# A change to a kernel

A Trainium2 kernel in raw Bass. Each change is traced through the code before it is run; then its result is given, and at the end why.

## The inputs

From the reference program:

~~~python
kernel_name = 'mk_recurrent_d2_jaxref_r8_d492d1'
~~~

The reference program's inputs, by name, type and shape:

~~~text
L0_attn_x: float32 [16, 256, 128]
L0_attn_A: float32 [64, 64]
L0_attn_Bw: float32 [64, 128]
L0_attn_Bb: float32 [64]
L0_attn_Cw: float32 [128, 64]
L0_attn_Cb: float32 [128]
L0_attn_Dw: float32 [128, 128]
L0_attn_Db: float32 [128]
L0_attn_W_ih: float32 [384, 128]
L0_attn_b_ih: float32 [384]
L0_attn_W_hh: float32 [384, 128]
L0_attn_b_hh: float32 [384]
L0_attn_proj_w: float32 [128, 128]
L0_attn_proj_b: float32 [128]
L0_attn_gate_w: float32 [2, 128]
L0_attn_gate_b: float32 [2]
L0_ffn_Wr: float32 [128, 8]
L0_ffn_W1: float32 [8, 128, 512]
L0_ffn_b1: float32 [8, 512]
L0_ffn_W2: float32 [8, 512, 128]
L0_ffn_b2: float32 [8, 128]
L1_attn_wq: float32 [1024, 128]
L1_attn_bq: float32 [1024]
L1_attn_wk: float32 [1024, 128]
L1_attn_bk: float32 [1024]
L1_attn_wv: float32 [1024, 128]
L1_attn_bv: float32 [1024]
L1_attn_wo: float32 [128, 1024]
L1_attn_bo: float32 [128]
L1_ffn_router_w: float32 [160, 128]
L1_ffn_expert_bias: float32 [160]
L1_ffn_w_gate: float32 [160, 64, 128]
L1_ffn_w_down: float32 [160, 128, 64]
L1_ffn_w_gate_shared: float32 [64, 128]
L1_ffn_w_down_shared: float32 [128, 64]
~~~

## The kernel

This version passes the check below. Parts that the changes do not touch are left out, as marked.

~~~python
from contextlib import ExitStack
import numpy as np
import concourse.bass as bass
from concourse import mybir
ALU = mybir.AluOpType
ACT = mybir.ActivationFunctionType
F32 = mybir.dt.float32
BF16 = mybir.dt.bfloat16
I32 = mybir.dt.int32
F32R = mybir.dt.float32r
U8 = mybir.dt.uint8
AX_X = mybir.AxisListType.X
P = 128
B, T = 16, 256
NTOK = B * T
NT = NTOK // P
NG = NTOK // 512
E0, F0 = 8, 512
FC = F0 // P
CAP0 = int(NTOK * 1.25 / E0)
SLOTS0 = 2 * CAP0 * E0
W0 = P + 2
UNITS0 = 2 * CAP0 // 256
STEPS_MOE = UNITS0 * E0 * 4
STEPS_BEFORE = 56
STEPS_ROUTING = 16
STEPS_RESIDENT = 0
EPS = 1e-5
HEADS, HD = 16, 64
PAIRS = HEADS // 2
E1, TOPK1, F1 = 160, 8, 64
SLOT_TILES = -(-(NTOK * TOPK1 // P + E1 // 2) // 8) * 8
SLOTS = SLOT_TILES * P
NBODY = SLOT_TILES // 8
HB = B // 2
class Count:
    def __init__(self, sem):
        self.sem, self.n = sem, 0
    def raised_by(self, ins):
        self.n += 1
        ins.then_inc(self.sem, 1)
        return self.n
def build(nc, x, gin_w, half_w, misc_w, cols, rows, b2, w1, b1, w2,
          attn_w, attn_cols, attn_rows, router, router_row, w_gate, w_down, shared_gate, shared_down,
          jcols, sel_w, iotas, out):
    with ExitStack() as ctx:
        def sb(name, shape, dt=F32):
            return ctx.enter_context(nc.sbuf_tensor(name, shape, dt))
        def bank(name):
            return ctx.enter_context(nc.psum_tensor(name, [P, 512], F32))
        def sem(name):
            return ctx.enter_context(nc.semaphore(name))
        x_tok = sb("x_tok", [P, NT, P])
        xn_buf = sb("xn_buf", [P, NT * W0])
        xn_tok = xn_buf[:, 0:NT * P].rearrange("p (n d) -> p n d", d=P)
        xn_wide = xn_buf[:, :].rearrange("p (n d) -> p n d", d=W0)
        xn0, xn0_ids = xn_wide[:, :, 0:P], xn_wide[:, :, P:W0].bitcast(I32)
        xnT = sb("xnT", [P, NTOK])
        ln_sum = sb("ln_sum", [P, NT])
        ln_mean = sb("ln_mean", [P, NT])
        ln_sq = sb("ln_sq", [P, NT])
        ln_std = sb("ln_std", [P, NT])
        ln_rstd = sb("ln_rstd", [P, NT])
        eps_col = sb("eps_col", [P, 1])
        misc = sb("misc", [P, 612])
        ident, upper, ones = misc[:, 0:128], misc[:, 128:256], misc[:, 256:384]
        dwT, desc, rgT = misc[:, 384:512], misc[:, 512:520], misc[:, 520:530]
        slot_base = misc[:, 530:546]
        spare = misc[:, 546:610]
        gate_bias = misc[:, 610:612]
        rows_sb = sb("rows_sb", [1, 3 * 128 + 10])
        layer0 = ExitStack()
        def sb(name, shape, dt=F32, stack=layer0):
            return stack.enter_context(nc.sbuf_tensor(name, shape, dt))
        ginw = sb("ginw", [P, 4 * 128])
        halfw = sb("halfw", [P, 7 * 128])
        proj_bias = halfw[:, 768:896]
        whr, whz, whn, aT, cwT, projT = (halfw[:, 128 * k:128 * k + 128] for k in range(6))
        cols_sb = sb("cols_sb", [P, 8])
        gin_bias = sb("gin_bias", [P, 4])
        gin = sb("gin", [P, 4, B, T])
        hist_g = sb("hist_g", [P, B, T + 1])
        hist_s = sb("hist_s", [P, B, T + 1])
        b2_sb = sb("b2_sb", [P, E0 * P])
        zeros = sb("zeros", [P, 8 * W0])
        w1_sb = sb("w1_sb", [P, 2, F0])
        w2_sb = sb("w2_sb", [P, 2, FC, P])
        b1_sb = sb("b1_sb", [P, E0 * FC])
        h_sb = sb("h_sb", [P, 2, 256])
        slots0_x = sb("slots0_x", [P, 2, W0])
        slots0_xT = sb("slots0_xT", [P, 256])
        slots0_y = sb("slots0_y", [P, 2, P])
        second = sb("second", [P, NT, P])
        slot_to = sb("slot_to", [P, NT, 2], I32)
        row_ids = sb("row_ids", [P, 2, 2, 2], I32)
# ... lines 96 to 139 left out
        place8 = sb("place8", [P, NT, TOPK1])
        slot = sb("slot", [P, NT, TOPK1], I32)
        w8 = sb("w8", [P, NT, TOPK1])
        top8 = sb("top8", [P, NT, TOPK1])
# ... lines 144 to 161 left out
        bf = small[:, 8 * E1 + 4 * P:].bitcast(BF16)
        upper_b, ones_b, sel_b = bf[:, 0:P], bf[:, P:2 * P], bf[:, 2 * P:2 * P + 63]
        tile_tot, tiles_ahead = bf[0:65, 320:320 + E1], bf[0:65, 320 + E1:320 + E1 + NT]
        chosen = under("chosen", 0, [P, NT, E1], BF16)
        attn_stack = ExitStack()
        def sb(name, shape, dt=F32, stack=attn_stack):
            return stack.enter_context(nc.sbuf_tensor(name, shape, dt))
        xb = sb("xb", [P, 2 * P])
        xr = sb("xr", [P, 2, T], F32R)
        qT = sb("qT", [P, 2, 2, T], F32R)
        kT = sb("kT", [P, 2, 2, T], F32R)
        v_sb = sb("v_sb", [P, 2, 2, P])
        probs = sb("probs", [P, 2, 2, T])
        probsT = sb("probsT", [P, 2, 2, T])
        negmax = xn_buf[:, NT * P + 28:NT * P + 32].rearrange("p (a i) -> p a i", a=2)
        sums = xn_buf[:, NT * P + 32:NT * P + 48].rearrange("p (j i a) -> p j i a", j=4, i=2)
        inverse = xn_buf[:, NT * P + 48:NT * P + 52]
        rsums = top8[:, :, :].rearrange("p n k -> p (n k)").rearrange("p (i a d) -> p i a d", i=2, a=2)
        rsumsT = sb("rsumsT", [P, T])
        ctxT = sb("ctxT", [P, 2 * P])
        attn_stack.close()
        def sb(name, shape, dt=F32):
            return ctx.enter_context(nc.sbuf_tensor(name, shape, dt))
        slots_x = xn_tok[:, 0:16, :].rearrange("p (u h s) d -> p u h (s d)", u=2, h=2)
        slots_xT = sb("slots_xT", [P, 2, 512])
        hid = sb("hid", [P, 2, 512])
        staged = xn_tok[:, 16:32, :].rearrange("p (u h s) d -> p u h (s d)", u=2, h=2)
        own = rows_g[:, 8:16, :].rearrange("p (h s) d -> p h (s d)", h=2)
        slots_y = sb("slots_y", [P, 2, 512])
        ps_rec = [bank("ps_rec0"), bank("ps_rec1")]
        ps_up = [bank("ps_up0"), bank("ps_up1")]
        ps_y = ctx.enter_context(nc.psum_tensor("ps_y", [P, 2, 512], F32))
        ps_t = [bank("ps_t0"), bank("ps_t1")]
        ps_r, ps_n, ps_zv, ps_rows = ps_rec[0], ps_rec[1], ps_t[0], ps_t[1]
        ps_qk, ps_v, ps_s, ps_ctx, ps_o = ps_rec[0], ps_rec[1], ps_up, ps_t[0], ps_t[1]
        x_loaded = [sem(f"x_loaded{c}") for c in range(4)]
        consts_loaded = sem("consts_loaded")
        w1_loaded = [sem("w1_loaded0"), sem("w1_loaded1")]
        w2_loaded = [sem("w2_loaded0"), sem("w2_loaded1")]
        dve_done = sem("dve_done")
        centred = sem("centred")
        squared = sem("squared")
        var_ready = sem("var_ready")
        std_ready = sem("std_ready")
        xn_ready = sem("xn_ready")
        turned = sem("turned")
        xnT_ready = sem("xnT_ready")
        gin_mm = sem("gin_mm")
        gin_act = sem("gin_act")
        gin_dve = sem("gin_dve")
        biases_ready = sem("biases_ready")
        cleared = sem("cleared")
        logits_ready = sem("logits_ready")
        routed0 = sem("routed0")
        exps_ready = sem("exps_ready")
        ranks_ready = sem("ranks_ready")
        zeroed0 = sem("zeroed0")
        row_scaled = sem("row_scaled")
        sil_ready = sem("sil_ready")
        gated = sem("gated")
        scattered0 = [sem("scattered0_even"), sem("scattered0_odd")]
        gathered0 = [sem("rows0_gathered_even"), sem("rows0_gathered_odd")]
        rnn_ready = sem("rnn_ready")
        ssm_ready = sem("ssm_ready")
        r_done = sem("r_done")
        n_done = sem("n_done")
        zv_done = sem("zv_done")
        thr_ready = sem("thr_ready")
        thzv_ready = sem("thzv_ready")
        sumn_ready = sem("sumn_ready")
        cand_ready = sem("cand_ready")
        x0_in = sem("x0_in")
        x0_turned = sem("x0_turned")
        x0T_ready = sem("x0T_ready")
        y0_out = sem("y0_out")
        y0_stored = sem("y0_stored")
        ids_kept = sem("row_ids_kept")
        rows_cleared = sem("rows_cleared")
        rows_sent = sem("rows_sent")
        up_ready = sem("up_ready")
        gelu_ready = sem("gelu_ready")
        down_done = sem("down_done")
        dve_step = sem("dve_step")
        silu_th = sem("silu_th")
        acc_final = sem("acc_final")
        y_ready = sem("y_ready")
        y_scaled = sem("y_scaled")
        y_used = sem("y_used")
        x1_ready = sem("x1_ready")
        stored = sem("stored")
        table_ready = sem("table_ready")
        attn_loaded = sem("attn_loaded")
        gate_loaded = sem("gate_loaded")
        experts_loaded = sem("experts_loaded")
        probs1_mm = sem("probs1_mm")
        probs1_ready = sem("probs1_ready")
        chosen_ready = sem("chosen_ready")
        counts_mm = sem("counts_mm")
        tot_ready = sem("tot_ready")
        place_mm = sem("place_mm")
        offs_ready = sem("offs_ready")
        slots_ready = sem("slots_ready")
        scattered = [sem("scattered_even"), sem("scattered_odd")]
        zeroed = sem("zeroed")
        table_stored = sem("table_stored")
        table_loaded = sem("table_loaded")
        bias_split = sem("bias_split")
        top_found = sem("top_found")
        marked = sem("marked")
        place_read = sem("place_read")
        xb_ready = sem("xb_ready")
        wq_scaled = sem("wq_scaled")
        w_split = sem("w_split")
        xr_high = sem("xr_high")
        xr_ready = sem("xr_ready")
        qk_high = sem("qk_high")
        q_mm = sem("q_mm")
        qk_ready = sem("qk_ready")
        v_mm = sem("v_mm")
        v_ready = sem("v_ready")
        scores_done = sem("scores_done")
        max_ready = sem("max_ready")
        exp_done = sem("exp_done")
        tr_done = sem("tr_done")
        pt_copied = [sem("pt_copied0"), sem("pt_copied1")]
        pv_done = sem("pv_done")
        normed = sem("normed")
        rsums_turned = sem("rsums_turned")
        rsumsT_ready = sem("rsumsT_ready")
        out_done = sem("out_done")
        o_evicted = sem("o_evicted")
        weights_done = sem("weights_done")
        acc1_used = sem("acc1_used")
        own_ready = [sem("own_ready0"), sem("own_ready1")]
        shared_mm = sem("shared_mm")
        shared_ready = sem("shared_ready")
        shared_y = sem("shared_y")
        y1_filled = sem("y1_filled")
        y1_part = sem("y1_part")
        y1_silu = sem("y1_silu")
        y1_done = sem("y1_done")
        gathered = [sem(f"gathered{i}") for i in range(16)]
        x_in = [[sem(f"x_in{h}_{u}") for u in range(2)] for h in range(2)]
        x_turned, xT_ready, up1_done, silu1_done, hT_ready, down1_done, y_out, y_stored = (
            [sem(f"{name}{h}") for h in range(2)] for name in
            ("x_turned", "xT_ready", "up1_done", "silu1_done", "hT_ready",
             "down1_done", "y_out", "y_stored"))
        recip_done = sem("recip_done")
        inverse_done = sem("inverse_done")
        staged_by_pool = [sem("staged_by_pool0"), sem("staged_by_pool1")]
        xs_dram = nc.dram_tensor("xs_dram", (SLOTS, P), F32, kind="Internal").ap()
        ys_dram = nc.dram_tensor("ys_dram", (SLOTS, P), F32, kind="Internal").ap()
        xs0_dram = nc.dram_tensor("xs0_dram", (SLOTS0 + 2 * NTOK, W0), F32, kind="Internal").ap()
        ys0_dram = nc.dram_tensor("ys0_dram", (1 + 2 * NTOK, P), F32, kind="Internal").ap()
        pair_dram = nc.dram_tensor("pair_dram", (4 * P,), U8, kind="Internal").ap()
        par_dram = nc.dram_tensor("par_dram", (4 * P,), F32, kind="Internal").ap()
        words = pair_row[:, :].bitcast(I32)
        def pair_of(engine, reg, s):
            word = engine.snap(reg, min_val=0, max_val=2 ** 31 - 1)
            return nc.s_assert_within((word // 256 ** s) % 128, 0, E1 // 2 - 1,
                                      skip_runtime_bounds_check_because="the table holds pairs")
        block = ctx.enter_context(nc.Block())
        @block.sync
        def _(sp):
            xd = x.rearrange("(n p) d -> p n d", p=P)
            for c in range(4):
                sp.dma_start(x_tok[:, 8 * c:8 * c + 8, :], xd[:, 8 * c:8 * c + 8, :]).then_inc(x_loaded[c], 16)
            sp.wait_ge(cleared, 1)
            for c in range(4):
                sp.wait_ge(x_loaded[c], 16)
            sp.wait_ge(consts_loaded, 16 * 7)
            with sp.Fori(0, SLOTS0 // 1024) as i:
                sp.dma_start(xs0_dram[bass.ds(i * 1024, 1024), :].rearrange("(p r) d -> p (r d)", p=P), zeros[:, :]) \
                    .then_inc(zeroed0, 16)
            for i in range(2 * NTOK // 1024):
                sp.dma_start(ys0_dram[1 + i * 1024:1025 + i * 1024, :].rearrange("(p r) d -> p (r d)", p=P),
                             zeros[:, 0:1024]).then_inc(rows_cleared, 16)
            with sp.Fori(0, SLOTS // 1024) as i:
                sp.dma_start(xs_dram[bass.ds(i * 1024, 1024), :].rearrange("(p r) d -> p (r d)", p=P), zeros[:, 0:1024]) \
                    .then_inc(zeroed, 16)
            def load_unit(g):
                sp.dma_start(slots0_x[:, :, :], xs0_dram[bass.ds(g * 256, 256), :].rearrange("(s p) d -> p s d", p=P)) \
                    .then_inc(x0_in, 16)
            for k in range(2):
                sp.wait_ge(scattered0[k], 16 * NT)
            load_unit(0)
            with sp.Fori(0, UNITS0 * E0) as g:
                sp.wait_ge(x0_turned, g + 1)
                sp.wait_ge(ids_kept, g + 1)
                load_unit((g + 1) % (UNITS0 * E0))
            sp.wait_ge(y0_stored, 32 * UNITS0 * E0)
            for g in range(NG):
                for k, dst in enumerate((xn_tok, second)):
                    row = 1 + k * NTOK + 512 * g
                    if g:
                        sp.wait_ge(gathered0[k], 16 * g)
                    sp.dma_start(dst[:, 4 * g:4 * g + 4, :],
                                 ys0_dram[row:row + 512, :].rearrange("(n p) d -> p n d", p=P)).then_inc(gathered0[k], 16)
            sp.wait_ge(x0_in, 16 * (UNITS0 * E0 + 1))
            sp.wait_ge(acc_final, NT)
            for dst, src in ((rT, router), (rrow, router_row), (jcol[:, :], jcols), (sel_f, sel_w), (iota[:, :], iotas)):
                sp.dma_start(dst, src).then_inc(consts_loaded, 16)
            sp.wait_ge(y_ready, NG)
            sp.wait_ge(zeroed, 16 * (SLOTS // 1024))
            for dst, src in ((aw[:, :, :], attn_w.rearrange("p (k n) -> p k n", k=4)),
                             (acols[:, :, :], attn_cols.rearrange("p (k n) -> p k n", k=2)),
                             (sg_w[:, :], shared_gate), (sd_w[:, :], shared_down),
                             (arows[:, :], attn_rows.partition_broadcast(P))):
                sp.dma_start(dst, src).then_inc(attn_loaded, 16)
            sp.wait_ge(x1_ready, NG)
            sp.wait_ge(var_ready, 5)
            sp.dma_start(gate1[:, :], w_gate).then_inc(gate_loaded, 16)
            sp.wait_ge(table_ready, 2)
            sp.dma_start(pair_dram.rearrange("(p c) -> p c", p=P), tile_u8[:, :]).then_inc(table_stored, 16)
            sp.dma_start(par_dram.rearrange("(p c) -> p c", p=P), tile_edge[:, :]).then_inc(table_stored, 16)
            sp.wait_ge(table_stored, 32)
            sp.dma_start(pair_row[:, :], pair_dram.rearrange("(a n) -> a n", a=1)).then_inc(table_loaded, 16)
            sp.dma_start(par_row, par_dram.partition_broadcast(P)).then_inc(table_loaded, 16)
            def load_down(c):
                sp.wait_ge(weights_done, (8 * c + 8) * TOPK1)
                for k in (10 * c, E1 // 4 + 10 * c):
                    sp.dma_start(down1[:, k:k + 10, :], w_down[:, k * P:(k + 10) * P].rearrange("p (k n) -> p k n", n=P)) \
                        .then_inc(experts_loaded, 16)
            for c in range(3):
                load_down(c)
            def load_slots(it, h, u):
                sp.dma_start(slots_x[:, u, h, :].rearrange("p (s d) -> p s d", d=P),
                             xs_dram[bass.ds(it * 1024 + h * 512, 512), :].rearrange("(s p) d -> p s d", p=P)) \
                    .then_inc(x_in[h][u], 16)
            def store_rows(it, h):
                sp.wait_ge(y_out[h], it + 2)
                sp.dma_start(ys_dram[bass.ds(it * 1024 + h * 512, 512), :].rearrange("(s p) d -> p s d", p=P),
                             slots_y[:, h, :].rearrange("p (s d) -> p s d", d=P)).then_inc(y_stored[h], 16)
            def expert_turn(it, u, stores=True):
                for h in range(2):
                    sp.wait_ge(x_turned[h], it + 1)
                    load_slots((it + 2) % NBODY, h, u)
                    if stores:
                        store_rows(it - 2, h)
            for k in range(2):
                sp.wait_ge(scattered[k], 16 * NT * TOPK1 // 2)
            for u in range(2):
                for h in range(2):
                    load_slots(u, h, u)
            load_down(3)
            for h in range(2):
                sp.sem_inc(y_stored[h], 16)
            for u in range(2):
                expert_turn(u, u, False)
            with sp.Fori(1, NBODY // 2) as i:
                for u in range(2):
                    expert_turn(i * 2 + u, u)
            for it in (NBODY - 2, NBODY - 1):
                for h in range(2):
                    store_rows(it, h)
            outd = out.rearrange("(n p) d -> p n d", p=P)
            for g in range(NG):
                sp.wait_ge(y1_done, g + 2)
                sp.dma_start(outd[:, 4 * g:4 * g + 4, :], x_tok[:, 4 * g:4 * g + 4, :]).then_inc(stored, 16)
            sp.wait_ge(stored, 16 * NG)
            sp.wait_ge(zeroed, 16 * (SLOTS // 1024))
            for h in range(2):
                for u in range(2):
                    sp.wait_ge(x_in[h][u], 16 * (NBODY // 2 + 1))
                sp.wait_ge(y_stored[h], 16 * (NBODY + 1))
        @block.gpsimd
        def _(pool):
            nc.gpsimd.memset(zeros[:, :], 0.0).then_inc(cleared, 1)
            def load_expert(e):
                pool.dma_start(w1_sb[:, e % 2, :], w1[e]).then_inc(w1_loaded[e % 2], 16)
                pool.dma_start(w2_sb[:, e % 2, :, :], w2[e].rearrange("(c p) d -> p c d", p=P)) \
                    .then_inc(w2_loaded[e % 2], 16)
            load_expert(0)
            load_expert(1)
            pool.wait_ge(xn_ready, 4)
            pool.wait_ge(cleared, 1)
            nc.gpsimd.memset(hist_s[64:128, :, :], 2.0).then_inc(cleared, 1)
            pool.wait_ge(cleared, 2)
            pool.wait_ge(routed0, 3)
            pool.wait_ge(zeroed0, 16 * (SLOTS0 // 1024))
            pool.wait_ge(rnn_ready, STEPS_RESIDENT + 1)
            for n in range(NT):
# ... lines 444 to 451 stand in the diff
                pool.wait_ge(x0_in, 16 * (g + 1))
                nc.gpsimd.tensor_copy(row_ids[:, g % 2, :, :], slots0_x[:, :, P:W0].bitcast(I32)).then_inc(ids_kept, 1)
            pool.wait_ge(rows_cleared, 16 * (2 * NTOK // 1024))
            pool.sem_inc(rows_sent, 1)
            keep_ids(0)
            for g in range(UNITS0 * E0):
                pool.wait_ge(y0_out, g + 2)
                pool.wait_ge(ids_kept, g + 1)
                for c in range(2):
                    k = (g % UNITS0 * 2 + c) // (CAP0 // P)
                    if c:
                        pool.wait_ge(y0_stored, 32 * g + 16)
                    nc.gpsimd.indirect_dma_start(ys0_dram, bass.IndirectOffsetOnAxis(ap=row_ids[:, g % 2, c, k:k + 1], axis=0),
                                                 slots0_y[:, c, :], None).then_inc(y0_stored, 16)
                    if c == 0 and g + 1 < UNITS0 * E0:
                        keep_ids(g + 1)
                pool.wait_ge(y0_stored, 32 * g + 32)
                pool.sem_inc(rows_sent, 1)
                if (g + 1) % UNITS0 == 0 and (g + 1) // UNITS0 + 1 < E0:
                    pool.wait_ge(down_done, 4 * (g + 1))
                    load_expert((g + 1) // UNITS0 + 1)
            for g in range(NG):
                tok = slice(512 * g, 512 * g + 512)
                pool.wait_ge(sil_ready, g // 2 + 1)
                pool.wait_ge(y_used, g + 1)
                nc.gpsimd.tensor_tensor(sil[:, tok], sil[:, tok], s_all[:, tok], ALU.mult).then_inc(gated, 1)
                pool.wait_ge(gated, g + 1)
                nc.gpsimd.tensor_tensor(x_all[:, tok], x_all[:, tok], sil[:, tok], ALU.add).then_inc(x1_ready, 1)
            w_qk = aw[:, 0:2, :].rearrange("p k n -> p (k n)")
            pool.wait_ge(wq_scaled, 3)
            nc.gpsimd.tensor_tensor(w_low[:, :], w_qk, w_qk_high[0].bitcast(F32), ALU.subtract).then_inc(w_split, 1)
            pool.wait_ge(zeroed, 16 * (SLOTS // 1024))
            for n in range(NT):
                pool.wait_ge(slots_ready, n // 8 + 1)
# ... lines 486 to 493 stand in the diff
            def stage(it, h, u, waits=True):
                pool.reg_load(pool_word[h], words[0:1, bass.ds(it * 2 + h, 1)])
                if waits:
                    pool.wait_ge(up1_done[h], it - 1)
                for s in range(4):
                    nc.gpsimd.tensor_copy(staged[:, u, h, P * s:P * s + P],
                                          gate1[:, bass.ds(pair_of(pool, pool_word[h], s) * P, P)]) \
                        .then_inc(staged_by_pool[h], 1)
            for k in range(2):
                pool.wait_ge(scattered[k], 16 * NT * TOPK1 // 2)
            pool.wait_ge(gate_loaded, 16)
            pool.wait_ge(table_loaded, 32)
            for u in range(2):
                for h in range(2):
                    stage(u, h, u, False)
            with pool.Fori(1, NBODY // 2) as i:
                for u in range(2):
                    for h in range(2):
                        stage(i * 2 + u, h, u)
            for h in range(2):
                pool.wait_ge(y_stored[h], 16 * (NBODY + 1))
            for i in range(NT * TOPK1):
                if i < 8:
                    pool.wait_ge(shared_mm, i + 1)
                elif i < 16 and i % 2 == 0:
                    pool.wait_ge(tr_done, 2 * HB * PAIRS + (i - 8) // 2)
                if i >= 16:
                    pool.wait_ge(acc1_used, i - 15)
                    if i % 2 == 0:
                        pool.wait_ge(tr_done, 2 * HB * PAIRS + (i - 16) // 2)
                if i >= 3:
                    pool.wait_ge(gathered[(i - 3) % 16], 16 * ((i - 3) // 16 + 1))
                nc.gpsimd.indirect_dma_start(rows_g[:, i % 16, :], None, ys_dram,
                                             bass.IndirectOffsetOnAxis(
                                                 ap=slot[:, i // TOPK1, i % TOPK1:i % TOPK1 + 1], axis=0)) \
                    .then_inc(gathered[i % 16], 16)
        @block.scalar
        def _(act):
            act.dma_start(misc[:, :], misc_w).then_inc(consts_loaded, 16)
            act.dma_start(ginw[:, :], gin_w).then_inc(consts_loaded, 16)
            act.dma_start(halfw[:, :], half_w).then_inc(consts_loaded, 16)
            act.dma_start(cols_sb[:, :], cols).then_inc(consts_loaded, 16)
            act.dma_start(rows_sb[:, :], rows).then_inc(consts_loaded, 16)
            act.dma_start(b2_sb[:, :], b2.partition_broadcast(P)).then_inc(consts_loaded, 16)
            act.dma_start(b1_sb[:, :], b1).then_inc(consts_loaded, 16)
            def square(layer, scratch, c):
                act.wait_ge(centred, 4 * layer + c + 1)
                nc.scalar.activation(scratch[:, 1024 * c:1024 * c + 1024].rearrange("p (n d) -> p n d", d=P),
                                     (xn0, xn_tok)[layer][:, 8 * c:8 * c + 8, :],
                                     ACT.Square).then_inc(squared, 1)
            def deviation(layer):
                act.wait_ge(var_ready, 4 + layer)
                nc.scalar.activation(ln_std[:, :], ln_sq[:, :], ACT.Sqrt, bias=eps_col[:, :], scale=1.0 / P) \
                    .then_inc(std_ready, 1)
            def deviation0(c):
                act.wait_ge(var_ready, c + 1)
                nc.scalar.activation(ln_std[:, 8 * c:8 * c + 8], ln_sq[:, 8 * c:8 * c + 8], ACT.Sqrt,
                                     bias=eps_col[:, :], scale=1.0 / P).then_inc(std_ready, 1)
            def gin_out(g):
                act.wait_ge(turned, g + 1)
                nc.scalar.copy(xnT[:, 512 * g:512 * g + 512], ps_t[g % 2][:, :]).then_inc(xnT_ready, 1)
                if g == 0:
                    act.wait_ge(biases_ready, 1)
                for k in range(2):
                    act.wait_ge(gin_mm, 4 * g + k + 1)
                    nc.scalar.activation(gin[:, k, 2 * g:2 * g + 2, :],
                                         ps_up[k][:, :].rearrange("p (b t) -> p b t", b=2),
                                         ACT.Identity, bias=gin_bias[:, k:k + 1]).then_inc(gin_act, 1)
            for c in range(4):
                square(0, scr2, c)
                if c == 0:
                    nc.scalar.activation(ln_rstd[:, NT - 1:NT], eps_col[:, :], ACT.Sqrt)
                deviation0(c)
                if c:
                    gin_out(2 * c - 2)
                    gin_out(2 * c - 1)
            for g in (NG - 2, NG - 1):
                gin_out(g)
            act.wait_ge(routed0, 1)
            nc.scalar.activation(scr[:, 0:256], scr[:, 0:256], ACT.Exp).then_inc(exps_ready, 1)
            nc.scalar.activation(gate[:, :, :], gate[:, :, :], ACT.Tanh, scale=0.5).then_inc(exps_ready, 1)
            def step(t):
                act.wait_ge(r_done, t + 1)
                nc.scalar.activation(th_r[:, :], ps_r[:, 0:16], ACT.Tanh, scale=0.5).then_inc(thr_ready, 1)
                act.wait_ge(zv_done, t + 1)
                nc.scalar.activation(th_zv[:, :, :].rearrange("p k b -> p (k b)"), ps_zv[:, 0:32], ACT.Tanh,
                                     scale=0.5).then_inc(thzv_ready, 1)
                act.wait_ge(sumn_ready, t + 1)
                nc.scalar.activation(cand[:, :], sumn[:, :], ACT.Tanh, scale=0.5).then_inc(cand_ready, 1)
            def rows_out(g):
                act.wait_ge(x0_turned, g + 1)
                nc.scalar.copy(slots0_xT[:, :], ps_rows[:, 0:256]).then_inc(x0T_ready, 1)
            def unit(e, g):
                for j, chunks in enumerate(((0,), (1, 2), (3,), ())):
                    step(STEPS_BEFORE + g * 4 + j)
                    for c in chunks:
                        act.wait_ge(up_ready, g * 4 + c + 1)
# ... lines 591 to 607 left out
            for g in range(NG):
# ... lines 609 to 613 left out
                if g < 4:
                    act.wait_ge(acc_final, 8 * g + 8)
                    nc.scalar.activation(sil[:, 1024 * g:1024 * g + 1024],
                                         xn_tok[:, 8 * g:8 * g + 8, :].rearrange("p n d -> p (n d)"), ACT.Tanh,
# ... lines 618 to 655 left out
            def gate_y1(m):
                act.wait_ge(acc1_used, m * 32)
                act.wait_ge(y1_done, m)
                nc.scalar.activation(th_y.rearrange("p (n d) -> p n d", d=P), xn_tok[:, bass.ds(m * 4 - 4, 4), :],
# ... lines 660 to 742 left out
        def _(pe):
            pe.wait_ge(consts_loaded, 16 * 7)
            def turn(g, layer=0):
# ... lines 746 to 748 left out
                for s in range(4):
                    last = nc.tensor.transpose(ps_t[g % 2][:, 128 * s:128 * s + 128], (xn0, xn_tok)[layer][:, 4 * g + s, :], ident)
# ... lines 751 to 1086 left out
        def _(dve):
# ... lines 1088 to 1094 left out
            def centre(layer, c):
# ... lines 1096 to 1098 left out
                V.tensor_tensor((xn0, xn_tok)[layer][:, s, :], x_tok[:, s, :], across(ln_mean[:, s], [P, 8, P]), ALU.subtract) \
# ... lines 1100 to 1108 left out
            def scale_rows(layer):
                dve.wait_ge(std_ready, 4 + layer)
                chain(V.reciprocal(ln_rstd[:, :], ln_std[:, :]))
                for c in range(4):
                    s = slice(8 * c, 8 * c + 8)
                    V.tensor_tensor(xn_tok[:, s, :], xn_tok[:, s, :], across(ln_rstd[:, s], [P, 8, P]), ALU.mult) \
# ... lines 1115 to 1294 left out
            def sum_rows(n, group):
                for k in range(2):
                    dve.wait_ge(gathered0[k], 16 * (group + 1))
                V.tensor_scalar(xn_tok[:, n, :], xn_tok[:, n, :], w0[:, n, 0:1], None, ALU.mult).then_inc(row_scaled, 1)
                dve.wait_ge(row_scaled, n + 1)
                V.scalar_tensor_tensor(out=xn_tok[:, n, :], in0=second[:, n, :], scalar=w0[:, n, 1:2],
                                       in1=xn_tok[:, n, :], op0=ALU.mult, op1=ALU.add).then_inc(acc_final, 1)
# ... lines 1302 to 1308 left out
            for g in range(NG):
# ... lines 1310 to 1317 left out
                if g % 2 == 0:
                    q = slice(512 * g, 512 * g + 1024)
                    dve.wait_ge(silu_th, g // 2 + 1)
                    V.scalar_tensor_tensor(out=sil[:, q], in0=sil[:, q], scalar=1.0,
                                           in1=xn_tok[:, :, :].rearrange("p n d -> p (n d)")[:, q],
# ... lines 1323 to 1367 left out
            chain(V.memset(junk[:, 0, :], 1.0))
            dve.wait_ge(counts_mm, 1)
            by_pair = ps_up[0][:, 0:E1].rearrange("p (k a) -> p k a", a=2)
            chain(V.tensor_reduce(cnt_f, by_pair, AX_X, ALU.add))
            chain(V.tensor_copy(cnt_even, by_pair[:, :, 0]))
            chain(V.tensor_scalar(cnt_i, cnt_f, float(P - 1), None, ALU.add))
            chain(V.tensor_scalar(cnt_i, cnt_i, 7, None, ALU.arith_shift_right))
            chain(V.tensor_copy(cnt_f, cnt_i))
            chain(V.tensor_tensor_scan(cnt_inc, junk[:, 0, 0:E1 // 2], cnt_f, 0.0, ALU.mult, ALU.add))
            dve.wait_ge(counts_mm, 2)
            V.tensor_copy(tile_tot[0:NT, :], ps_up[1][0:NT, 0:E1]).then_inc(tot_ready, 1)
            offs2 = offs.rearrange("p (k a) -> p k a", a=2)
            chain(V.tensor_tensor(cnt_f, cnt_inc, cnt_f, ALU.subtract))
            chain(V.tensor_scalar(offs2[:, :, 0], cnt_f, float(P), None, ALU.mult))
            chain(V.tensor_tensor(first_odd, offs2[:, :, 0], cnt_even, ALU.add))
            chain(V.tensor_copy(offs2[:, :, 1], first_odd))
            chain(V.tensor_copy(bias_b, offs[0:65, :]))
            V.tensor_copy(tile_tot[32:33, :], bias_b[32:33, :])
            V.tensor_tensor(tile_tot[64:65, :], offs[64:65, :], bias_b[64:65, :], ALU.subtract).then_inc(offs_ready, 1)
            def places_of(n):
                dve.wait_ge(place_read, n + 1)
                return V.max(place8[:, n, :], place[:, n, :])
            def slots_of(c):
                q = slice(8 * c, 8 * c + 8)
                V.tensor_scalar(slot[:, q, :], place8[:, q, :], -1.0, None, ALU.add).then_inc(slots_ready, 1)
            for n in range(NT):
                dve.wait_ge(place_mm, n + 1)
                V.tensor_tensor(place[:, n, :], ps_rec[n % 2][:, 0:E1], chosen[:, n, :], ALU.mult) \
                    .then_inc(place_read, 1)
                if n >= 1:
                    found = places_of(n - 1)
                    if n % 8 == 0:
                        chain(found)
                        slots_of(n // 8 - 1)
            chain(places_of(NT - 1))
            slots_of(3)
            chain(V.tensor_reduce(ln_sum[:, :], top8[:, :, :], AX_X, ALU.add))
            def tile_table():
                dve.wait_ge(weights_done, 4 * TOPK1)
                for c in range(4):
                    chain(V.tensor_scalar(junk[:, c % 2, 0:E1 // 2], cnt_inc, jcol[:, c:c + 1], None, ALU.is_le))
                    last = V.tensor_reduce(tile_e[:, c:c + 1], junk[:, c % 2, 0:E1 // 2], AX_X, ALU.add)
                chain(last)
                chain(V.tensor_scalar(tile_e[:, :], tile_e[:, :], float(E1 // 2 - 1), None, ALU.min))
                V.tensor_copy(tile_u8[:, :], tile_e[:, :]).then_inc(table_ready, 1)
                for c in range(4):
                    last = V.scalar_tensor_tensor(out=junk[:, c % 2, 0:E1 // 2], in0=pair_iota, scalar=tile_e[:, c:c + 1],
                                                  in1=first_odd, op0=ALU.is_equal, op1=ALU.mult,
                                                  accum_out=tile_edge[:, c:c + 1])
                    chain(last)
                V.scalar_tensor_tensor(out=tile_edge[:, :], in0=jcol[:, :], scalar=-float(P), in1=tile_edge[:, :],
                                       op0=ALU.mult, op1=ALU.add).then_inc(table_ready, 1)
            def weights_of(n, k):
                if not (isinstance(n, int) and n == 0 and k < 2):
                    dve.wait_ge(weights_done, n * TOPK1 + k - 1)
                V.scalar_tensor_tensor(out=junk[:, k % 2, :], in0=place[:, n, :], scalar=place8[:, n, k:k + 1],
                                       in1=comb[:, n, :], op0=ALU.is_equal, op1=ALU.mult,
                                       accum_out=w8[:, n, k:k + 1]).then_inc(weights_done, 1)
            def add_row(m, t4, k):
                n = m * 4 + t4
                dve.wait_ge(gathered[(t4 % 2) * 8 + k], 16 * (m * 2 + t4 // 2 + 1))
                row = rows_g[:, (t4 % 2) * 8 + k, :]
                if k:
                    dve.wait_ge(acc1_used, m * 32 + t4 * 8 + k)
                V.scalar_tensor_tensor(out=xn_tok[:, n, :], in0=row, scalar=w8[:, n, k:k + 1],
                                       in1=xn_tok[:, n, :], op0=ALU.mult, op1=ALU.add).then_inc(acc1_used, 1)
            def output_part(m, k):
                q = bass.ds(m * 4 - 4, 4)
                th = th_y.rearrange("p (n d) -> p n d", d=P)
                if k == 0:
                    dve.wait_ge(y1_silu, m)
                    V.scalar_tensor_tensor(out=th, in0=th, scalar=1.0, in1=xn_tok[:, q, :],
                                           op0=ALU.add, op1=ALU.mult).then_inc(y1_part, 1)
                elif k == 1:
                    dve.wait_ge(y1_part, m * 2 - 1)
                    V.tensor_tensor(th, th, att[:, q, :], ALU.mult).then_inc(y1_part, 1)
                else:
                    dve.wait_ge(y1_part, m * 2)
                    V.scalar_tensor_tensor(out=x_tok[:, q, :], in0=th, scalar=0.5, in1=x_tok[:, q, :],
                                           op0=ALU.mult, op1=ALU.add).then_inc(y1_done, 1)
            def inputs_low(b, x):
                dve.wait_ge(xr_high, b + 1 + x)
                V.tensor_tensor(xr[:, 1, :], xnT[:, bass.ds((b % B) * T, T)], xr[:, 0, :].bitcast(F32), ALU.subtract) \
                    .then_inc(xr_ready, 1)
            def qk_low(p, j, x):
                dve.wait_ge(qk_high, p + 1 + x)
                for k, dst in enumerate((qT, kT)):
                    last = V.scalar_tensor_tensor(out=dst[:, j % 2, 1, :], in0=ps_qk[:, T * k:T * k + T],
                                                  scalar=acols[:, k, j:j + 1], in1=dst[:, j % 2, 0, :].bitcast(F32),
                                                  op0=ALU.add, op1=ALU.subtract)
                last.then_inc(qk_ready, 1)
            def values_out(p, j, x, waits):
                dve.wait_ge(v_mm, p + 1 + x)
                if waits:
                    dve.wait_ge(pv_done, p - 1)
                V.tensor_tensor(v_sb[:, j % 2, :, :], ps_v[:, 0:2 * P].rearrange("p (i d) -> p i d", i=2),
                                arows[:, P * j:P * j + P].unsqueeze(1).to_broadcast([P, 2, P]), ALU.add) \
                    .then_inc(v_ready, 1)
            def invert_sums(p, j):
                dve.wait_ge(exp_done, p * 4 + 4)
                V.reciprocal(inverse[:, :], sums[:, j % 4, :, :].rearrange("p i a -> p (i a)")).then_inc(inverse_done, 1)
            def spread_sums(p, waits):
                dve.wait_ge(inverse_done, p + 1)
                if waits:
                    dve.wait_ge(rsums_turned, p)
                V.tensor_copy(rsums[:, :, :, :].rearrange("p i a d -> p (i a) d"),
                              inverse[:, :].unsqueeze(2).to_broadcast([P, 4, HD])).then_inc(recip_done, 1)
            def normalise(p):
                dve.wait_ge(pv_done, p + 1)
                dve.wait_ge(rsumsT_ready, p + 1)
                V.tensor_tensor(ctxT[:, :], ps_ctx[:, 0:T], rsumsT[:, :], ALU.mult).then_inc(normed, 1)
            def output_out(b):
                dve.wait_ge(out_done, b * PAIRS + PAIRS)
                V.tensor_tensor(att[:, bass.ds(b * 2, 2), :], ps_o[:, 0:2 * P].rearrange("p (i d) -> p i d", i=2),
                                arows[:, HEADS * HD:].unsqueeze(1).to_broadcast([P, 2, P]), ALU.add) \
                    .then_inc(o_evicted, 1)
            def side_work(b, j, x, rows):
                for k in rows:
                    if x == 0:
                        weights_of(b * 4 + j // 2, j % 2 * 4 + k)
                    else:
# ... lines 1489 to 1530 left out
            dve.wait_ge(weights_done, NT * TOPK1)
            chain(V.tensor_scalar(ln_sum[:, :], ln_sum[:, :], 1e-9, None, ALU.add))
            chain(V.reciprocal(ln_mean[:, :], ln_sum[:, :]))
            chain(V.tensor_tensor(w8[:, :, :], w8[:, :, :], across(ln_mean[:, :], [P, NT, TOPK1]), ALU.mult))
# ... lines 1535 to 1570 left out
            for g in range(NG):
                dve.wait_ge(shared_y, g + 1)
                V.tensor_copy(xn_tok[:, 4 * g:4 * g + 4, :], ps_t[g % 2][:, :].rearrange("p (n d) -> p n d", d=P)) \
# ... lines 1574 to 1587 left out
    I = {k: np.asarray(v) for k, v in inputs.items()}
# ... lines 1589 to 1636 left out
~~~

## The check

Each version is built for the chip and then run in the instruction-level simulator with its race detector on. The run must end, and the outputs must be finite and agree with the reference within bounds. A version can fail by a data race, a semaphore race, a deadlock, NaN or inf, wrong values, a read of memory that it has not written, or a refusal by the build. The simulator fills memory that was never written with NaN and refuses most reads of bytes that still belong to an earlier tile.

## Change 1, to the kernel above

~~~diff
--- before.py
+++ after.py
@@ -444,8 +444,8 @@
                 if n >= 4:
                     pool.wait_ge(rnn_ready, STEPS_ROUTING + n * 6 // 5 - 2)
                 for k in range(2):
-                    if n:
-                        pool.wait_ge(scattered0[k], 16 * n)
+                    if n >= 2:
+                        pool.wait_ge(scattered0[k], 16 * (n - 1))
                     nc.gpsimd.indirect_dma_start(xs0_dram, bass.IndirectOffsetOnAxis(ap=slot_to[:, n, k:k + 1], axis=0),
                                                  xn_wide[:, n, :], None).then_inc(scattered0[k], 16)
             def keep_ids(g):
@@ -486,8 +486,8 @@
                 for k in range(TOPK1):
                     if n and k % 2 == 0:
                         pool.wait_ge(tr_done, (n * TOPK1 + k) // 2 - 3)
-                    if n or k >= 2:
-                        pool.wait_ge(scattered[k % 2], 16 * (n * (TOPK1 // 2) + k // 2))
+                    if n or k >= 4:
+                        pool.wait_ge(scattered[k % 2], 16 * (n * (TOPK1 // 2) + k // 2 - 1))
                     nc.gpsimd.indirect_dma_start(xs_dram, bass.IndirectOffsetOnAxis(ap=slot[:, n, k:k + 1], axis=0),
                                                  xn_tok[:, n, :], None).then_inc(scattered[k % 2], 16)
             pool_word = [pool.alloc_register(f"pool_word{h}") for h in range(2)]
~~~

### Trace

1. The hunks.
 - Hunk 1, first expert scatter: the wait on `scattered0[k]` before token tile n goes from `16 * n` (from n=1) to `16 * (n - 1)` (from n=2). It touches `xn_wide`, `slot_to`, `xs0_dram` and two semaphores.
 - Hunk 2, second expert scatter: the wait on `scattered[k % 2]` drops by 16, and the first waited k at n=0 moves from 2 to 4. It touches `xn_tok`, `slot`, `xs_dram` and two semaphores.

2. Hunk 1 by hand, for `scattered0[0]`. At n=0 there is no wait and DMA 0 is issued, adding 16. At n=1 there is no wait, so DMA 1 is issued while DMA 0 may be in flight. At n=2 the pool waits for 16 with 32 already promised. At n=16 it waits for 240 with 256 promised. At n=31 it waits for 480 with 496 promised. Before the change, the value at n=2 was 32 with 32 promised, so every increment was needed and only one set of increments could meet the wait.

3. Do indirect writes collide in DRAM now that more are in flight? The base already issues k=0 and k=1 into `xs0_dram` without ordering them against each other. The buffer has `SLOTS0 + 2 * NTOK` rows, room for a separate row per dropped choice. The lines computing `slot_to` are left out, so distinctness cannot be read directly; the existing overlap of the two streams already relies on it. No new data collision is visible.

4. Is a source row or a destination reused too early? The first reader, sync, does `sp.wait_ge(scattered0[k], 16 * NT)` = 512 for both k before `load_unit(0)`. All 32 DMAs per semaphore give exactly 512, so this wait needs every increment. The printed refill of `xn_tok` from `ys0_dram` is later on the same sync stream. Data consumers remain covered.

5. Can the n=2 wait be met by different increments? The Trainium skill's DMA page says the engines of one DMA finish independently, each posting +1, and that an earlier DMA through the same queue is not guaranteed to have written before a later one. It also says two in-flight DMAs sharing one semaphore can fill each other's count. At n=2 the value 16 may be 16 from DMA 0, or 10 from DMA 0 and 6 from DMA 1. Nothing printed between the issues at n=0 and n=1 orders DMA 0's completion: the routing wait with `rnn_ready` starts only at n=4, and it counts recurrence steps, not scatters. The other stream's wait concerns a different semaphore. The wait therefore has no unique set of increments.

6. Hunk 2 by hand. At n=0, k=0..3 go without a wait on the scatter semaphores, so even holds DMAs k=0 and k=2, 32 promised. At k=4 the wait is `16 * (0 + 2 - 1)` = 16 on even, with 32 promised. At n=1, k=0 it is `16 * (4 + 0 - 1)` = 48, with 64 promised. At n=31, k=7 it is `16 * (124 + 3 - 1)` = 2016 on odd, with 2032 promised. The same ambiguity stands at each. The `tr_done` waits count tensor engine work and complete no scatter.

7. Do the final waits of hunk 2 hold? `16 * NT * TOPK1 // 2` = 2048 on each parity, reached by 128 DMAs of 16. Both sync and pool wait for it before the source regions are used as `slots_x` and `staged`. That closes the data side.

8. Could anything hang? Each relaxed threshold is lower than before and above zero where it is used (16 at its first use), and the total increments are unchanged. Every wait is reachable. No operand, shape or allocation changes, so space and operand legality stay as they were.

9. How do other multi-DMA semaphores in the kernel compare? `zeroed` and `stored` are waited at full totals, `gathered[(i - 3) % 16]` has one DMA in flight per semaphore, and `x_in` is split by h and u. Each of those waits asks for everything issued on that semaphore. The changed waits alone ask for a partial sum while two DMAs are outstanding.

10. Weighing: the values written should be unaffected, since consumers wait for the totals. The earliest fault is the n=2 wait for 16 on `scattered0[0]`, met by increments of either of two unordered DMAs, and it arises in the issue structure itself. A detector that checks semaphore counts should report it there. The remaining doubt is whether it accepts partial counts on one gpsimd queue. The forecast is a semaphore race.

Verdict before the run: it fails with a semaphore race (chance of passing: 14 in 100).

### Result

The version failed with a semaphore race.

~~~text
SemaphoreRace: Pool (I-350) waits for semaphore $130 scattered0_even >= 16, which can be met by Pool (I-338) (incremented it to 16) and also by Pool (I-344) (incremented it to 32): on hardware the wait may pass after either.
~~~

## Trying a fix

Step 5 found this fault: `scattered0_even >= 16` is the n=2 wait for k=0, with I-338 (n=0) and I-344 (n=1) both outstanding. Step 6's waits repeat the slip. Each wait must count everything issued on its semaphore; waiting after every pair does so without new semaphores.

~~~diff
--- before.py
+++ after.py
@@ -445,6 +445,6 @@
                     pool.wait_ge(rnn_ready, STEPS_ROUTING + n * 6 // 5 - 2)
                 for k in range(2):
-                    if n >= 2:
-                        pool.wait_ge(scattered0[k], 16 * (n - 1))
+                    if n and n % 2 == 0:
+                        pool.wait_ge(scattered0[k], 16 * n)
                     nc.gpsimd.indirect_dma_start(xs0_dram, bass.IndirectOffsetOnAxis(ap=slot_to[:, n, k:k + 1], axis=0),
                                                  xn_wide[:, n, :], None).then_inc(scattered0[k], 16)
@@ -487,6 +487,6 @@
                     if n and k % 2 == 0:
                         pool.wait_ge(tr_done, (n * TOPK1 + k) // 2 - 3)
-                    if n or k >= 4:
-                        pool.wait_ge(scattered[k % 2], 16 * (n * (TOPK1 // 2) + k // 2 - 1))
+                    if (n or k >= 4) and k % 4 < 2:
+                        pool.wait_ge(scattered[k % 2], 16 * (n * (TOPK1 // 2) + k // 2))
                     nc.gpsimd.indirect_dma_start(xs_dram, bass.IndirectOffsetOnAxis(ap=slot[:, n, k:k + 1], axis=0),
                                                  xn_tok[:, n, :], None).then_inc(scattered[k % 2], 16)
~~~

The n=2 wait becomes 32 with exactly 32 promised; in the second scatter, n=0, k=4 also waits for 32 of 32. Later waits again count all earlier increments, and later issues follow the wait. Two scatters per semaphore may still overlap, while the totals 512 and 2048 stay. No semaphore is added. The remaining risk is a row conflict between newly overlapping scatters, or a left-out wait on a partial count; both seem unlikely. Chance of passing: 88 in 100.

The patched version passed the check.

The run confirms that pairing the waits passes the check; it was not run on a chip, and no run tested the second hunk alone. The patch removes the ambiguity but adds more order than needed: at even n, both earlier scatters on a semaphore must land, so the rolling overlap is lost. "Each wait must count everything issued" is too strict: an uncounted increment ordered after the counted ones is safe.

## Why change 1 failed

The rule is the one the Trainium skill's DMA page supports: a wait on a semaphore is ambiguous when two unordered DMAs can both supply its count and it asks for less than the two add together. Before the change, `16 * n` asked for every increment already issued on the semaphore, and the next scatter was issued only after that wait. In the second scatter the old threshold gave the same protection.

On a chip the mixed count is real, but the printed readers wait for full totals (512 and 2048 in the failing version), so the partial waits only throttle issue. Data harm is unlikely. Whether the looser throttle could overfill the Pool descriptor ring is not settled by any printed figure.

The trace in hindsight. Step 5 decided it and holds, as do the counts in steps 2 and 6. Step 3 leaned on the left-out `slot_to` lines and said so. The last sentence of step 9 can be checked only for the printed waits, since many waits on DMA semaphores stand in left-out lines. The result settles step 10's doubt: the checker does not accept this ambiguous partial count on one gpsimd queue. The failing run stopped before the second site in step 6; the patched version no longer has the partial count there.

To carry over. When a wait on a shared DMA semaphore is relaxed to allow more transfers in flight, compare its threshold with everything already issued on that semaphore. If unordered transfers can both supply a smaller threshold, either give each in-flight transfer its own semaphore or wait for whole batches, even if later readers wait for the full total.
